# A change to a kernel

A Trainium2 kernel in raw Bass. Each change is traced through the code before it is run; then its result is given, and at the end why.

## The inputs

The reference program's inputs, by name, type and shape:

~~~text
x: float32 [6250, 256]
src: int32 [106250]
dst: int32 [106250]
edge_type_16: int32 [106250]
edge_weight1: float32 [106250, 1]
L0_gnn_weight: float32 [16, 256, 256]
L0_gnn_gate_weight: float32 [16, 256, 1]
L0_ffn_router_w: float32 [8, 256]
L0_ffn_w1: float32 [8, 256, 256]
L0_ffn_b1: float32 [8, 256]
L0_ffn_w2: float32 [8, 256, 256]
L0_ffn_b2: float32 [8, 256]
~~~

## The kernel

This version passes the check below. Parts that the changes do not touch are left out, as marked.

~~~python
import concourse.bass as bass
from concourse import mybir
from contextlib import ExitStack
FP32 = mybir.dt.float32
I32 = mybir.dt.int32
ALU = mybir.AluOpType
ACT = mybir.ActivationFunctionType
AX = mybir.AxisListType
N, E, R, F = 6250, 106250, 16, 256
P = 128
KH = F // P
EXP = 8
TILES = -(-N // P)
LAST_ROWS = N - (TILES - 1) * P
BATCH = 2 * P
BATCHES = -(-N // BATCH)
NPAD = BATCHES * BATCH
GROUP = 4 * P
GPI = 8
GROUPS = -(-E // GROUP)
ROUNDS = GROUPS // GPI
FULL = E // GROUP
REST = E - FULL * GROUP
WIN = 128
AGGW = NPAD + WIN
THIRD = (8, 16)
SLOTS = 4
EPS = 1e-5
RSQRT_MAGIC = float(0x5F3759DF)
assert GROUPS == ROUNDS * GPI and P < FULL < 2 * P
class Chain:
    def __init__(self, engine, sem, base=0):
        self.engine, self.sem, self.base, self.n = engine, sem, base, 0
    def __call__(self, instruction):
        instruction.then_inc(self.sem, 1)
        self.n += 1
        self.engine.wait_ge(self.sem, self.base + self.n)
def build(nc, x, src, dst, etype, eweight, gw, ggate, router, w1, b1, w2, b2, out):
    assert GPI * 4 * F == R * F * 2
    table = nc.dram_tensor("message_table", (N * R, F), FP32, kind="Internal").ap()
    group_dram = nc.dram_tensor("group_numbers", (2 * P, 2), FP32, kind="Internal").ap()
    ctx = ExitStack()
    with ctx:
        def sb(name, shape, dt=FP32):
            return ctx.enter_context(nc.sbuf_tensor(name, shape, dt))
        def sem(name):
            return ctx.enter_context(nc.semaphore(name))
        res = sb("res", [P, 2 * BATCHES, F])
# ... lines 49 to 54 left out
        w1s = sb("w1s", [P, EXP, KH, F])
        w2s = sb("w2s", [P, EXP, KH, F])
        b2s = sb("b2s", [EXP, F])
# ... lines 58 to 77 left out
        S = sb("S", [P, SLOTS, 4, WIN])
        red = sb("red", [P, 2])
        span = sb("span", [P, 2, 2])
        acc = sb("acc", [P, 2, F])
        grow = acc[0:1, :, :].rearrange("o u f -> o (u f)").rearrange("o (g k) -> o g k", k=2)
        scan = sb("scan", [1, 2, 64])
        half = sb("half", [1, 2, GPI // 2 * ROUNDS])
        low_tab = sb("low_tab", [1, GROUPS], I32)
        extra_tab = sb("extra_tab", [1, ROUNDS], I32)
        ready_tab = sb("ready_tab", [1, 64], I32)
        aggS = hT[:, :, :, :].rearrange("p u h q -> p (u h q)").rearrange("p (h n) -> p h n", h=KH)
        tokS = hn
        xT = sb("xT", [P, KH, BATCH])
        hid = sb("hid", [P, 2, KH, BATCH])
        lg = sb("lg", [P, 2, EXP])
        pr = sb("pr", [P, 2, EXP])
        comb = sb("comb", [P, 2, EXP])
        cmp = sb("cmp", [P, 2, EXP, EXP])
        cmp2 = sb("cmp2", [P, 2, EXP, EXP])
        lower = sb("lower", [P, EXP, EXP])
        col = sb("col", [P, 2])
        combT = sb("combT", [EXP, 2, P])
        bank = [ctx.enter_context(nc.psum_tensor(f"bank{n}", [P, 512], FP32)) for n in range(8)]
        x_in = [sem(f"x_in{n}") for n in range(5)]
        small_in, b2_in, raw_in, grow_in = sem("small_in"), sem("b2_in"), sem("raw_in"), sem("grow_in")
# ... lines 103 to 123 left out
        relu_ok, agg_tr, tok_chain, tok_ok, tok_tr, xT_ok = (
            sem("relu_ok"), sem("agg_tr"), sem("tok_chain"), sem("tok_ok"), sem("tok_tr"), sem("xT_ok"))
        logit_mm, exp_ready, exp_ok, route_chain = (
            sem("logit_mm"), sem("exp_ready"), sem("exp_ok"), sem("route_chain"))
        comb_ok = sem("comb_ok")
        comb_tr, combT_ok, bias_mm, acc_init = sem("comb_tr"), sem("combT_ok"), sem("bias_mm"), sem("acc_init")
        h_mm, hid_ok, y_mm, y_added = sem("h_mm"), sem("hid_ok"), sem("y_mm"), sem("y_added")
        out_done, acc_free = sem("out_done"), sem("acc_free")
        hold = sem("hold")
        block = ctx.enter_context(nc.Block())
        @block.sync
        def _(sp):
            def load_x(n, t0, t1):
                sp.dma_start(res[:, t0:t1, :], x[t0 * P:t1 * P, :].rearrange("(t p) f -> p t f", p=P)
                             ).then_inc(x_in[n], 16)
# ... lines 139 to 162 left out
            sp.wait_ge(res_zero, 1)
            sp.dma_start(res[0:LAST_ROWS, TILES - 1, :], x[(TILES - 1) * P:N, :]).then_inc(x_in[4], 16)
            sp.dma_start(b2s[:, :], b2).then_inc(b2_in, 16)
            def write_half(slot, q2, node, count, rows_n=P):
                sp.wait_ge(evac_act, count)
                sp.wait_ge(evac_dve, count)
                span_ = R * F // 2
                dstv = table[bass.ds(node * R, rows_n * R), :].rearrange("(n r) f -> n (r f)", r=R)
                sp.dma_start(dstv[:, q2 * span_:(q2 + 1) * span_], rows[0:rows_n, slot, q2 * span_:(q2 + 1) * span_]
                             ).then_inc(table_out[slot], 16)
            def write_tiles(i0, i1):
                with sp.Fori(i0, i1) as i:
                    write_half(0, 0, i * (2 * P), i * 8 + 4)
                    write_half(0, 1, i * (2 * P), i * 8 + 6)
                    write_half(1, 0, i * (2 * P) + P, i * 8 + 8)
                    sp.wait_ge(table_out[0], i * 32 + 32)
                    sp.sem_inc(rows_free, 1)
                    write_half(1, 1, i * (2 * P) + P, i * 8 + 10)
                    sp.wait_ge(table_out[1], i * 32 + 32)
                    sp.sem_inc(rows_free, 1)
# ... lines 183 to 190 left out
            write_half(0, 1, (TILES - 1) * P, (TILES - 1) * 4 + 6, LAST_ROWS)
            sent = sp.alloc_register("sent")
            sp.reg_mov(sent, 0)
            sp.sem_inc(acc_free, 1)
            sp.wait_ge(tabs_ok, 1)
            with sp.Fori(0, ROUNDS) as i:
                lo = sp.value_load(ready_tab[0:1, bass.ds(i, 1)], min_val=0, max_val=BATCHES)
                hi = sp.value_load(ready_tab[0:1, bass.ds(i + 1, 1)], min_val=0, max_val=BATCHES)
                first = sp.snap((lo < 1) * 1 + lo, min_val=0, max_val=BATCHES)
                with sp.If(first < hi):
                    with sp.Fori(first, hi):
                        b = sp.snap(sent, min_val=0, max_val=BATCHES - 2)
                        sp.wait_ge(y_added, b * (2 * EXP) + (2 * EXP + 2))
                        sp.dma_start(out[bass.ds(b * BATCH, BATCH), :].rearrange("(u p) f -> p u f", p=P),
                                     acc[:, :, :]).then_inc(out_done, 16)
                        sp.wait_ge(out_done, b * 16 + 16)
                        sp.sem_inc(acc_free, 1)
                        sp.reg_add(sent, sent, 1)
            sp.wait_ge(y_added, BATCHES * 2 * EXP + 2)
            left = N - (BATCHES - 1) * BATCH
            for u in range(2):
                n0 = (BATCHES - 1) * BATCH + u * P
                n1 = min(n0 + P, N)
                if n1 > n0:
                    sp.dma_start(out[n0:n1, :], acc[0:n1 - n0, u, :]).then_inc(out_done, 16)
            sp.wait_ge(out_done, 16 * (BATCHES - 1) + 16 * (-(-left // P)))
        @block.gpsimd
        def _(pool):
            chain = Chain(pool, pool_chain)
            chain(pool.memset(small[:, :], 0.0))
            pool.sem_inc(small_zero, 1)
            chain(pool.memset(ident[:, :], 0.0))
            pool.affine_select(out=ident[:, :], in_=ident[:, :], compare_op=ALU.not_equal, fill=1.0, base=0,
                               pattern=[[-1, P]], channel_multiplier=1).then_inc(ident_ok, 1)
            pool.memset(raw[:, 0, 1, :].bitcast(I32), 0)
            pool.memset(raw[:, 1, 1, :].bitcast(I32), NPAD - 1)
            pool.memset(raw[:, 2, 1, :].bitcast(I32), 0)
            pool.memset(raw[:, 3, 1, :], 0.0).then_inc(raw_zero, 1)
            pool.iota(iotai[:, :], pattern=[[1, WIN]], base=0, channel_multiplier=0).then_inc(iota_ok, 1)
            pool.wait_ge(iota_ok, 1)
            pool.tensor_copy(iota[:, :], iotai[:, :]).then_inc(iota_ok, 1)
            chain(pool.memset(lower[:, :, :], 1.0))
            chain(pool.affine_select(out=lower[:, :, :], in_=lower[:, :, :], compare_op=ALU.is_gt, fill=0.0, base=0,
                                     pattern=[[1, EXP], [-1, EXP]], channel_multiplier=0))
            pool.wait_ge(span_ok, 1)
            chain(pool.tensor_copy(raw[:, 1, :, :], raw[:, 1, :, :].bitcast(I32)))
            for b in range(2):
                chain(pool.tensor_scalar(raw[:, 1, b, :], raw[:, 1, b, :], span[:, b, 0:1], None, ALU.subtract))
            chain(pool.tensor_scalar(raw[:, 0, :, :], raw[:, 0, :, :].bitcast(I32), float(R), None, ALU.mult))
            chain(pool.tensor_copy(raw[:, 2, :, :], raw[:, 2, :, :].bitcast(I32)))
            pool.tensor_tensor(raw[:, 0, :, :], raw[:, 0, :, :], raw[:, 2, :, :], ALU.add
                               ).then_inc(edges_ok, 1)
            pool.dma_start(group_dram.rearrange("(b q) k -> q b k", q=P), span[:, :, :]).then_inc(span_out, 16)
            pool.wait_ge(span_out, 16)
            pool.dma_start(grow[:, :, :], group_dram.rearrange("(o g) k -> o g k", o=1)).then_inc(grow_in, 16)
            pool.wait_ge(edge_ev[0], 3)
            pool.wait_ge(edge_ev[1], 3)
            pool.wait_ge(table_out[0], 32 * (TILES // 2 + 1))
            pool.wait_ge(table_out[1], 32 * (TILES // 2))
            pool.sem_inc(hold, 1)
            passes = pool.alloc_register("passes")
            pool.reg_mov(passes, 0)
            with pool.Fori(0, ROUNDS // 2) as i:
                for h in range(2):
                    extra = pool.value_load(extra_tab[0:1, bass.ds(i * 2 + h, 1)], min_val=0, max_val=NPAD // WIN)
                    p = pool.snap(passes, min_val=0, max_val=1 << 20)
                    pool.wait_ge(seg_mm, p * GPI + 1)
                    pool.sem_inc(hold, 1)
                    pool.tensor_copy(idx[:, h, :], keyT[:, bass.ds(i * (2 * GPI) + h * GPI, GPI), :].rearrange("p g j -> p (g j)")
                                     ).then_inc(idx_ok, 1)
                    pool.wait_ge(idx_ok, i * 2 + (h + 1))
                    for r in range(GPI):
                        pool.wait_ge(seg_mm, p * GPI + (r + 1))
                        pool.sem_inc(turn_free, 1)
                        for j in range(4):
                            pool.indirect_dma_start(
                                out=ring[:, r * 4 + j, :], out_offset=None, in_=table[:, :],
                                in_offset=bass.IndirectOffsetOnAxis(ap=idx[:, h, r * 4 + j:r * 4 + j + 1], axis=0),
                            ).then_inc(gathered[r], 16)
                    pool.reg_add(passes, passes, extra + 1)
        @block.scalar
        def _(act):
# ... lines 273 to 278 left out
            def copy_hT(u, t):
                act.wait_ge(tr_done, t + 3)
                act.wait_ge(mm_done, t * 8 + 8)
                act.activation(hT[:, u, :, :], bank[4 + u][:, 0:KH * P].rearrange("p (h q) -> p h q", h=KH), ACT.Copy
                               ).then_inc(hT_ok, 1)
            def gates_and_rows(u, t):
                act.wait_ge(gate_mm, t + 1)
                act.wait_ge(rows_free, t + 1)
                act.activation(gate[:, u, :], bank[6][:, 0:R], ACT.Sigmoid).then_inc(gate_ok, 1)
                act.wait_ge(gate_ok, t + 2)
                for k in range(4):
# ... lines 290 to 297 left out
            def part1(i0, i1):
                with act.Fori(i0, i1) as i:
                    copy_hT(1, i * 2 + 1)
                    gates_and_rows(0, i * 2)
                    copy_hT(0, i * 2 + 2)
                    gates_and_rows(1, i * 2 + 1)
            part1(0, THIRD[1])
            for n, dst_ in ((0, keyT), (2, relT), (4, wT)):
                act.wait_ge(edge_tr, n + 1)
                act.activation(dst_[:, 0:P, :].rearrange("p g j -> p j g"),
                               bank[7][:, :].rearrange("p (j g) -> p j g", j=4), ACT.Copy).then_inc(edge_ev[0], 1)
            part1(THIRD[1], TILES // 2)
            gates_and_rows(0, TILES - 1)
            act.sem_inc(hid_ok, 2)
            act.wait_ge(tabs_ok, 1)
            done = act.alloc_register("batches")
            act.reg_mov(done, 0)
            mixed = act.alloc_register("mixed")
            act.reg_mov(mixed, 0)
            def experts(b):
                for e in range(EXP):
                    act.wait_ge(h_mm, b * EXP + (e + 1))
                    act.wait_ge(y_mm, b * EXP + (e + 1))
                    for h in range(KH):
                        ins = act.activation(hid[:, e % 2, h, :], bank[2 + e % 2][:, h * BATCH:(h + 1) * BATCH],
                                             ACT.Gelu, bias=smallT[:, 0, 64 + e * KH + h:65 + e * KH + h])
                    ins.then_inc(hid_ok, 1)
            with act.Fori(0, ROUNDS) as i:
                lo = act.value_load(ready_tab[0:1, bass.ds(i, 1)], min_val=0, max_val=BATCHES)
                hi = act.value_load(ready_tab[0:1, bass.ds(i + 1, 1)], min_val=0, max_val=BATCHES)
                with act.If(lo < hi):
                    with act.Fori(lo, hi):
                        f = act.snap(done, min_val=0, max_val=BATCHES - 1)
                        with act.If(f > 0):
# ... lines 332 to 334 left out
                        act.activation(xT[:, :, :], bank[6][:, :].rearrange("p (h n) -> p h n", h=KH), ACT.Copy
                                       ).then_inc(xT_ok, 1)
                        act.wait_ge(exp_ready, f + 1)
                        act.activation(pr[:, :, :], lg[:, :, :], ACT.Exp).then_inc(exp_ok, 1)
                        act.reg_add(done, done, 1)
            experts(BATCHES - 1)
        @block.vector
        def _(dve):
            dve.sem_inc(evac_dve, 2)
            dve.memset(res[:, TILES - 1:2 * BATCHES, :], 0.0).then_inc(res_zero, 1)
            def rstd_of(chain, width):
                v, y, t = var[:, 0:width], rstd[:, 0:width], tmp[:, 0:width]
                chain(dve.tensor_scalar(v, mv[:, 0:width, 1], EPS, None, ALU.add))
                chain(dve.tensor_scalar(ybits[:, 0:width], v.bitcast(I32), 1, None, ALU.arith_shift_right))
                chain(dve.tensor_scalar(y.bitcast(I32), ybits[:, 0:width], -1.0, RSQRT_MAGIC, ALU.mult, ALU.add))
                for _ in range(3):
                    chain(dve.tensor_tensor(t, y, y, ALU.mult))
                    chain(dve.tensor_tensor(t, t, v, ALU.mult))
                    chain(dve.tensor_scalar(t, t, -0.5, 1.5, ALU.mult, ALU.add))
                    chain(dve.tensor_tensor(y, y, t, ALU.mult))
            def stats(chain, tile):
                for u in range(2):
                    dve.sem_inc(hold, 1)
                    chain(dve.bn_stats(stat[:, u, :], tile(u)))
                for u in range(2):
                    dve.sem_inc(hold, 1)
                    chain(dve.bn_aggr(mv[:, u, :], stat[:, u, :]))
                rstd_of(chain, 2)
            def norm_pair(chain, t):
                for u in range(2):
                    dve.wait_ge(tr_done, t + (1 + u))
                    dve.sem_inc(hold, 1)
                    dve.tensor_scalar(hn[:, u, :], res[:, bass.ds(t + u, 1), :].rearrange("p o f -> p (o f)"),
                                      mv[:, u, 0:1], rstd[:, u:u + 1], ALU.subtract, ALU.mult).then_inc(ln_pair, 1)
            def rows_of(t):
                return lambda u: res[:, bass.ds(t + u, 1), :].rearrange("p o f -> p (o f)")
            def evacuate(u, t, k):
                q = 2 * k + 1
                dve.wait_ge(mm_done, t * 8 + (q + 17))
                dve.tensor_tensor(rows[:, u, 2 * q * F:(2 * q + 2) * F].rearrange("p (r f) -> p r f", r=2),
                                  bank[q % 4][:, :].rearrange("p (r f) -> p r f", r=2),
                                  gate[:, u, 2 * q:2 * q + 2].unsqueeze(2).to_broadcast([P, 2, F]), ALU.mult
                                  ).then_inc(evac_dve, 1)
            LINKS = 4 + 3 + 12
# ... lines 379 to 400 left out
            dve.wait_ge(raw_in, 12 * 16)
            dve.tensor_reduce(span[:, :, 0], raw[:, 1, :, :].bitcast(I32), AX.X, ALU.min).then_inc(span_ok2, 1)
            dve.tensor_reduce(red[:, :], raw[:, 1, :, :].bitcast(I32), AX.X, ALU.max).then_inc(span_ok2, 1)
            dve.wait_ge(span_ok2, 2)
            dve.tensor_tensor(span[:, :, 1], red[:, :], span[:, :, 0], ALU.subtract).then_inc(span_ok, 1)
            dve.wait_ge(x_in[2], 16)
            dve.wait_ge(x_in[3], 16)
            part1(THIRD[0], THIRD[1])
            chain = Chain(dve, tab_chain)
            dve.wait_ge(grow_in, 16)
            lows, spans = grow[0:1, 0:GROUPS, 0], grow[0:1, 0:GROUPS, 1]
            chain(dve.tensor_copy(low_tab[0:1, :], lows))
            def over_groups(v, k, op):
                a = v.rearrange("o (r g) -> o r g", g=GPI)
                n = GPI // 2
                dst_ = half[0:1, k, :].rearrange("o (r g) -> o r g", g=n)
                chain(dve.tensor_tensor(dst_, a[:, :, 0:n], a[:, :, n:2 * n], op))
                while n > 1:
                    n //= 2
                    chain(dve.tensor_tensor(dst_[:, :, 0:n], dst_[:, :, 0:n], dst_[:, :, n:2 * n], op))
                return dst_[:, :, 0]
            widest = over_groups(spans, 0, ALU.max)
            chain(dve.tensor_scalar(extra_tab[0:1, :], widest, 1.0 / WIN, 0.5 / WIN - 0.5, ALU.mult, ALU.add))
            lowest = over_groups(lows, 1, ALU.min)
            chain(dve.memset(scan[0:1, :, :], float(NPAD)))
            chain(dve.tensor_copy(scan[0:1, 0, 0:ROUNDS - 1], lowest[:, 1:ROUNDS]))
            step, k = 1, 0
            while step < ROUNDS:
                chain(dve.tensor_tensor(scan[0:1, 1 - k, 0:ROUNDS], scan[0:1, k, 0:ROUNDS],
                                         scan[0:1, k, step:step + ROUNDS], ALU.min))
                step, k = 2 * step, 1 - k
            chain(dve.memset(ready_tab[0:1, :], 0))
            chain(dve.tensor_scalar(ready_tab[0:1, 1:1 + ROUNDS], scan[0:1, k, 0:ROUNDS], 1.0 / BATCH,
                                     0.5 / BATCH - 0.5, ALU.mult, ALU.add))
            dve.sem_inc(tabs_ok, 1)
            for n, dst_ in ((1, keyT), (3, relT), (5, wT)):
                dve.wait_ge(edge_tr, n + 1)
                dve.tensor_copy(dst_[:, P:GROUPS, :].rearrange("p g j -> p j g"),
                                bank[6][:, :].rearrange("p (j g) -> p j g", j=4)[:, :, 0:GROUPS - P]).then_inc(edge_ev[1], 1)
            dve.wait_ge(x_in[4], 16)
            part1(THIRD[1], TILES // 2)
# ... lines 442 to 447 left out
            dve.sem_inc(added, 2)
            dve.sem_inc(shifted, 1)
            dve.sem_inc(y_added, 2)
            dve.wait_ge(tabs_ok, 1)
            dve.wait_ge(iota_ok, 2)
            dve.wait_ge(edge_ev[0], 3)
            dve.wait_ge(edge_ev[1], 3)
            dve.wait_ge(agg_zero, 1)
            passes = dve.alloc_register("passes")
            done = dve.alloc_register("batches")
            base = dve.alloc_register("base")
            lows_r = [dve.alloc_register(f"low{r}") for r in range(GPI)]
            dve.reg_mov(passes, 0)
            dve.reg_mov(done, 0)
            mixed = dve.alloc_register("mixed")
            dve.reg_mov(mixed, 0)
            def experts(b):
                dve.wait_ge(bias_mm, b + 1)
                dve.wait_ge(acc_free, b + 1)
                dve.tensor_tensor(acc[:, :, :], bank[7][:, :].rearrange("p (u f) -> p u f", u=2),
                                  res[:, bass.ds(b * 2, 2), :], ALU.add).then_inc(acc_init, 1)
                dve.wait_ge(acc_init, b + 1)
                for e in range(EXP):
                    dve.wait_ge(y_mm, b * EXP + (e + 3))
                    for u in range(2):
                        dve.wait_ge(y_added, b * (2 * EXP) + (2 * e + u + 1))
                        dve.scalar_tensor_tensor(acc[:, u, :], bank[4 + e % 2][:, u * F:(u + 1) * F],
                                                 comb[:, u, e:e + 1], acc[:, u, :], ALU.mult, ALU.add
                                                 ).then_inc(y_added, 1)
            TOK_LINKS = 1 + LINKS
            ROUTE_LINKS = 2 + 2 + 5 + 5
            def tokens(f):
                c = Chain(dve, tok_chain, f * TOK_LINKS)
                pair = res[:, bass.ds(f * 2, 2), :]
                dve.wait_ge(agg_tr, f + 2)
                chain_in = dve.tensor_tensor(pair, bank[6][:, :].rearrange("p (u f) -> p u f", u=2), pair, ALU.add)
                c(chain_in)
                stats(c, rows_of(f * 2))
                for u in range(2):
                    dve.tensor_scalar(tokS[:, u, :], rows_of(f * 2)(u), mv[:, u, 0:1], rstd[:, u:u + 1],
                                      ALU.subtract, ALU.mult).then_inc(tok_ok, 1)
                assert c.n == TOK_LINKS
                dve.wait_ge(tok_ok, f * 3 + 2)
                dve.tensor_tensor(pair, pair, tokS[:, :, :], ALU.add).then_inc(tok_ok, 1)
            def route(f):
                c = Chain(dve, route_chain, f * ROUTE_LINKS)
                dve.wait_ge(logit_mm, f + 1)
                L = bank[7][:, 0:2 * EXP].rearrange("p (u e) -> p u e", u=2)
                c(dve.tensor_reduce(col[:, :], L, AX.X, ALU.max))
                dve.tensor_tensor(lg[:, :, :], L, col[:, :].unsqueeze(2).to_broadcast([P, 2, EXP]), ALU.subtract
                                  ).then_inc(exp_ready, 1)
                dve.wait_ge(exp_ok, f + 1)
                c(dve.tensor_reduce(col[:, :], pr[:, :, :], AX.X, ALU.add))
                c(dve.reciprocal(col[:, :], col[:, :]))
                c(dve.tensor_tensor(pr[:, :, :], pr[:, :, :], col[:, :].unsqueeze(2).to_broadcast([P, 2, EXP]), ALU.mult))
                pj = pr[:, :, :].unsqueeze(2).to_broadcast([P, 2, EXP, EXP])
                pe_ = pr[:, :, :].unsqueeze(3).to_broadcast([P, 2, EXP, EXP])
                low_ = lower[:, :, :].unsqueeze(1).to_broadcast([P, 2, EXP, EXP])
                c(dve.tensor_tensor(cmp[:, :, :, :], pj, pe_, ALU.is_gt))
                c(dve.tensor_tensor(cmp2[:, :, :, :], pj, pe_, ALU.is_equal))
                c(dve.tensor_tensor(cmp2[:, :, :, :], cmp2[:, :, :, :], low_, ALU.mult))
                c(dve.tensor_tensor(cmp[:, :, :, :], cmp[:, :, :, :], cmp2[:, :, :, :], ALU.add))
                c(dve.tensor_reduce(lg[:, :, :], cmp[:, :, :, :], AX.X, ALU.add))
                c(dve.scalar_tensor_tensor(pr[:, :, :], lg[:, :, :], 1.5, pr[:, :, :], ALU.is_lt, ALU.mult))
                c(dve.tensor_reduce(col[:, :], pr[:, :, :], AX.X, ALU.add))
                c(dve.tensor_scalar(col[:, :], col[:, :], 1e-12, None, ALU.max))
                c(dve.reciprocal(col[:, :], col[:, :]))
                dve.wait_ge(y_added, f * (2 * EXP) + 2)
                dve.wait_ge(comb_tr, f + 1)
                c(dve.tensor_tensor(comb[:, :, :], pr[:, :, :], col[:, :].unsqueeze(2).to_broadcast([P, 2, EXP]), ALU.mult))
                assert c.n == ROUTE_LINKS, c.n
                dve.sem_inc(comb_ok, 1)
            def combT_copy(b):
                dve.wait_ge(comb_tr, b + 2)
                dve.tensor_copy(combT[:, :, :], bank[7][0:EXP, 0:2 * P].rearrange("e (u p) -> e u p", u=2)
                                ).then_inc(combT_ok, 1)
            with dve.Fori(0, ROUNDS) as i:
                extra = dve.value_load(extra_tab[0:1, bass.ds(i, 1)], min_val=0, max_val=NPAD // WIN)
                dve.load(lows_r, low_tab[0:1, bass.ds(i * GPI, GPI)])
                with dve.Fori(0, extra + 1) as w:
                    p = dve.snap(passes, min_val=0, max_val=1 << 20)
                    for r in range(GPI + 1):
                        if r < GPI:
                            g = i * GPI + r
                            dve.wait_ge(shifted, p + 1)
                            dve.wait_ge(seg_mm, p * GPI + (r + 1 + GPI - SLOTS))
                            dve.sem_inc(hold, 1)
                            for j in range(4):
# ... lines 536 to 539 left out
                            ins.then_inc(S_ok, 1)
                        if r >= 1:
                            s = r - 1
                            low_ = dve.snap(lows_r[s], min_val=0, max_val=NPAD - 1)
                            dve.reg_alu(base, low_ + w * WIN, NPAD, ALU.min)
                            to = dve.snap(base, min_val=0, max_val=NPAD)
                            dve.wait_ge(seg_mm, p * GPI + (s + GPI + 1))
                            dve.wait_ge(added, p * GPI + (s + 2))
                            window = aggv[:, :, bass.ds(to, WIN)]
                            dve.tensor_tensor(window, window,
                                              bank[s % 2][:, 0:KH * WIN].rearrange("p (h n) -> p h n", h=KH), ALU.add
                                              ).then_inc(added, 1)
                    dve.wait_ge(S_ok, p * GPI + GPI)
                    dve.sem_inc(hold, 1)
                    moved = relT[:, bass.ds(i * GPI, GPI), :]
                    dve.tensor_scalar(moved, moved, float(WIN), None, ALU.subtract).then_inc(shifted, 1)
                    dve.reg_add(passes, passes, 1)
                lo = dve.value_load(ready_tab[0:1, bass.ds(i, 1)], min_val=0, max_val=BATCHES)
                hi = dve.value_load(ready_tab[0:1, bass.ds(i + 1, 1)], min_val=0, max_val=BATCHES)
                with dve.If(lo < hi):
                    with dve.Fori(lo, hi):
                        f = dve.snap(done, min_val=0, max_val=BATCHES - 1)
                        dve.wait_ge(added, dve.snap(passes, min_val=0, max_val=1 << 20) * GPI + 2)
                        dve.wait_ge(agg_tr, f + 1)
                        dve.sem_inc(hold, 1)
                        dve.tensor_scalar(aggS[:, :, :], aggv[:, :, bass.ds(f * BATCH, BATCH)], 0.0, None, ALU.max
                                          ).then_inc(relu_ok, 1)
                        with dve.If(f > 0):
                            combT_copy(dve.snap(mixed, min_val=0, max_val=BATCHES - 2))
                        tokens(f)
                        with dve.If(f > 0):
                            experts(dve.snap(mixed, min_val=0, max_val=BATCHES - 2))
                            dve.reg_add(mixed, mixed, 1)
                        route(f)
                        dve.reg_add(done, done, 1)
            combT_copy(BATCHES - 1)
            experts(BATCHES - 1)
        @block.tensor
        def _(pe):
# ... lines 579 to 585 left out
            def transposes(u, t):
                pe.wait_ge(ln_pair, t + 1)
                pe.wait_ge(hT_ok, t + 1)
                for h in range(KH):
                    ins = pe.transpose(bank[4 + u][:, h * P:(h + 1) * P], hn[:, u, h * P:(h + 1) * P], ident[:, :])
                ins.then_inc(tr_done, 1)
# ... lines 592 to 607 left out
            def part1(i0, i1):
                with pe.Fori(i0, i1) as i:
                    transposes(1, i * 2 + 1)
                    messages(0, i * 2)
                    transposes(0, i * 2 + 2)
                    messages(1, i * 2 + 1)
# ... lines 614 to 637 left out
            done = pe.alloc_register("batches")
            pe.reg_mov(passes, 0)
            pe.reg_mov(done, 0)
            mixed = pe.alloc_register("mixed")
            pe.reg_mov(mixed, 0)
            def combine_T(b):
                pe.wait_ge(comb_ok, b + 1)
                for u in range(2):
                    ins = pe.transpose(bank[7][0:EXP, u * P:(u + 1) * P], comb[:, u, :], ident[:, :])
                ins.then_inc(comb_tr, 1)
            def experts(b):
                def hidden(e):
                    pe.wait_ge(hid_ok, b * EXP + (e + 1))
                    for m in range(KH):
                        for h in range(KH):
                            ins = pe.matmul(bank[2 + e % 2][:, m * BATCH:(m + 1) * BATCH],
                                            w1s[:, e, h, m * P:(m + 1) * P], xT[:, h, :], start=h == 0, stop=h == KH - 1)
                    ins.then_inc(h_mm, 1)
                def project(e):
                    pe.wait_ge(hid_ok, b * EXP + (e + 3))
                    pe.wait_ge(y_added, b * (2 * EXP) + max(2 * e, 1))
                    for u in range(2):
                        for m in range(KH):
                            ins = pe.matmul(bank[4 + e % 2][:, u * F:(u + 1) * F], hid[:, e % 2, m, u * P:(u + 1) * P],
                                            w2s[:, e, m, :], start=m == 0, stop=m == KH - 1)
                    ins.then_inc(y_mm, 1)
                hidden(0)
                pe.wait_ge(combT_ok, b + 1)
                for u in range(2):
                    ins = pe.matmul(bank[7][:, u * F:(u + 1) * F], combT[:, u, :], b2s[:, :], start=True, stop=True)
                ins.then_inc(bias_mm, 1)
                for e in range(EXP):
                    if e + 1 < EXP:
                        hidden(e + 1)
                    project(e)
            with pe.Fori(0, ROUNDS) as i:
                extra = pe.value_load(extra_tab[0:1, bass.ds(i, 1)], min_val=0, max_val=NPAD // WIN)
                with pe.Fori(0, extra + 1):
                    p = pe.snap(passes, min_val=0, max_val=1 << 20)
                    for r in range(GPI):
                        pe.wait_ge(gathered[r], i * 64 + 64)
                        pe.wait_ge(S_ok, p * GPI + (r + 1))
                        pe.wait_ge(added, p * GPI + (r + 1))
                        for h in range(KH):
                            for j in range(4):
                                ins = pe.matmul(bank[r % 2][:, h * WIN:(h + 1) * WIN], ring[:, r * 4 + j, h * P:(h + 1) * P],
                                                S[:, r % SLOTS, j, :], start=j == 0, stop=j == 3)
                        ins.then_inc(seg_mm, 1)
                    pe.reg_add(passes, passes, 1)
                lo = pe.value_load(ready_tab[0:1, bass.ds(i, 1)], min_val=0, max_val=BATCHES)
                hi = pe.value_load(ready_tab[0:1, bass.ds(i + 1, 1)], min_val=0, max_val=BATCHES)
                with pe.If(lo < hi):
                    with pe.Fori(lo, hi):
                        f = pe.snap(done, min_val=0, max_val=BATCHES - 1)
                        with pe.If(f > 0):
                            combine_T(pe.snap(mixed, min_val=0, max_val=BATCHES - 2))
                        pe.wait_ge(relu_ok, f + 1)
                        for u in range(2):
                            for h in range(KH):
# ... lines 697 to 706 left out
                                                   tokS[:, u, h * P:(h + 1) * P], ident[:, :])
                        ins.then_inc(tok_tr, 1)
                        pe.wait_ge(xT_ok, f + 1)
                        for u in range(2):
                            for h in range(KH):
                                ins = pe.matmul(bank[7][:, u * EXP:(u + 1) * EXP], xT[:, h, u * P:(u + 1) * P],
                                                routerT[:, h, :], start=h == 0, stop=h == KH - 1)
                        ins.then_inc(logit_mm, 1)
                        pe.reg_add(done, done, 1)
            combine_T(BATCHES - 1)
            experts(BATCHES - 1)
_INPUTS = ["x", "src", "dst", "edge_type_16", "edge_weight1", "L0_gnn_weight", "L0_gnn_gate_weight",
           "L0_ffn_router_w", "L0_ffn_w1", "L0_ffn_b1", "L0_ffn_w2", "L0_ffn_b2"]
def kernel(**inputs):
    import numpy as np
    import concourse.bacc as bacc
    from concourse import mybir as mb
    from concourse.bass_utils import run_bass_kernel_spmd as run
    nc = bacc.Bacc("TRN2", target_bir_lowering=False, num_devices=1)
    arrays = {"in_" + k: np.ascontiguousarray(inputs[k]) for k in _INPUTS}
    args = [nc.dram_tensor(k, a.shape, mb.dt.from_np(a.dtype), kind="ExternalInput").ap() for k, a in arrays.items()]
    args.append(nc.dram_tensor("out", (N, F), mb.dt.float32, kind="ExternalOutput").ap())
    build(nc, *args)
    return run(nc, [arrays], core_ids=[0]).results[0]["out"]
~~~

## The check

Each version is built for the chip and then run in the instruction-level simulator with its race detector on. The run must end, and the outputs must be finite and agree with the reference within bounds. A version can fail by a data race, a semaphore race, a deadlock, NaN or inf, wrong values, a read of memory that it has not written, or a refusal by the build. The simulator fills memory that was never written with NaN and refuses most reads of bytes that still belong to an earlier tile.

## Change 1, to the kernel above

~~~diff
--- before.py
+++ after.py
@@ -82,20 +82,20 @@
         grow = acc[0:1, :, :].rearrange("o u f -> o (u f)").rearrange("o (g k) -> o g k", k=2)
         scan = sb("scan", [1, 2, 64])
         half = sb("half", [1, 2, GPI // 2 * ROUNDS])
-        low_tab = sb("low_tab", [1, GROUPS], I32)
-        extra_tab = sb("extra_tab", [1, ROUNDS], I32)
-        ready_tab = sb("ready_tab", [1, 64], I32)
+        tab = sb("tab", [1, ROUNDS, 4 + GPI], I32)
         aggS = hT[:, :, :, :].rearrange("p u h q -> p (u h q)").rearrange("p (h n) -> p h n", h=KH)
         tokS = hn
         xT = sb("xT", [P, KH, BATCH])
         hid = sb("hid", [P, 2, KH, BATCH])
         lg = sb("lg", [P, 2, EXP])
         pr = sb("pr", [P, 2, EXP])
+        rank = sb("rank", [P, 2, EXP])
         comb = sb("comb", [P, 2, EXP])
         cmp = sb("cmp", [P, 2, EXP, EXP])
         cmp2 = sb("cmp2", [P, 2, EXP, EXP])
         lower = sb("lower", [P, EXP, EXP])
         col = sb("col", [P, 2])
+        top = sb("top", [P, 2])
         combT = sb("combT", [EXP, 2, P])
         bank = [ctx.enter_context(nc.psum_tensor(f"bank{n}", [P, 512], FP32)) for n in range(8)]
         x_in = [sem(f"x_in{n}") for n in range(5)]
@@ -125,11 +125,16 @@
             sem("relu_ok"), sem("agg_tr"), sem("tok_chain"), sem("tok_ok"), sem("tok_tr"), sem("xT_ok"))
         logit_mm, exp_ready, exp_ok, route_chain = (
             sem("logit_mm"), sem("exp_ready"), sem("exp_ok"), sem("route_chain"))
-        comb_ok = sem("comb_ok")
-        comb_tr, combT_ok, bias_mm, acc_init = sem("comb_tr"), sem("combT_ok"), sem("bias_mm"), sem("acc_init")
+        comb_ok, top_ok = sem("comb_ok"), sem("top_ok")
+        comb_tr, combT_ok, bias_mm, acc_done = sem("comb_tr"), sem("combT_ok"), sem("bias_mm"), sem("acc_done")
         h_mm, hid_ok, y_mm, y_added = sem("h_mm"), sem("hid_ok"), sem("y_mm"), sem("y_added")
         out_done, acc_free = sem("out_done"), sem("acc_free")
         hold = sem("hold")
+        def round_numbers(engine, i, registers):
+            engine.load(registers, tab[0:1, bass.ds(i, 1), 0:len(registers)].rearrange("o r k -> o (r k)"))
+            return (engine.snap(registers[0], min_val=0, max_val=NPAD // WIN),
+                    engine.snap(registers[1], min_val=0, max_val=BATCHES),
+                    engine.snap(registers[2], min_val=0, max_val=BATCHES))
         block = ctx.enter_context(nc.Block())
         @block.sync
         def _(sp):
@@ -191,22 +196,22 @@
             write_half(0, 1, (TILES - 1) * P, (TILES - 1) * 4 + 6, LAST_ROWS)
             sent = sp.alloc_register("sent")
             sp.reg_mov(sent, 0)
+            row = [sp.alloc_register(f"row{k}") for k in range(4)]
             sp.sem_inc(acc_free, 1)
             sp.wait_ge(tabs_ok, 1)
             with sp.Fori(0, ROUNDS) as i:
-                lo = sp.value_load(ready_tab[0:1, bass.ds(i, 1)], min_val=0, max_val=BATCHES)
-                hi = sp.value_load(ready_tab[0:1, bass.ds(i + 1, 1)], min_val=0, max_val=BATCHES)
+                _, lo, hi = round_numbers(sp, i, row)
                 first = sp.snap((lo < 1) * 1 + lo, min_val=0, max_val=BATCHES)
                 with sp.If(first < hi):
                     with sp.Fori(first, hi):
                         b = sp.snap(sent, min_val=0, max_val=BATCHES - 2)
-                        sp.wait_ge(y_added, b * (2 * EXP) + (2 * EXP + 2))
+                        sp.wait_ge(acc_done, b + 1)
                         sp.dma_start(out[bass.ds(b * BATCH, BATCH), :].rearrange("(u p) f -> p u f", p=P),
                                      acc[:, :, :]).then_inc(out_done, 16)
                         sp.wait_ge(out_done, b * 16 + 16)
                         sp.sem_inc(acc_free, 1)
                         sp.reg_add(sent, sent, 1)
-            sp.wait_ge(y_added, BATCHES * 2 * EXP + 2)
+            sp.wait_ge(acc_done, BATCHES)
             left = N - (BATCHES - 1) * BATCH
             for u in range(2):
                 n0 = (BATCHES - 1) * BATCH + u * P
@@ -252,7 +257,8 @@
             pool.reg_mov(passes, 0)
             with pool.Fori(0, ROUNDS // 2) as i:
                 for h in range(2):
-                    extra = pool.value_load(extra_tab[0:1, bass.ds(i * 2 + h, 1)], min_val=0, max_val=NPAD // WIN)
+                    extra = pool.value_load(tab[0:1, bass.ds(i * 2 + h, 1), 0:1].rearrange("o r k -> o (r k)"),
+                                            min_val=0, max_val=NPAD // WIN)
                     p = pool.snap(passes, min_val=0, max_val=1 << 20)
                     pool.wait_ge(seg_mm, p * GPI + 1)
                     pool.sem_inc(hold, 1)
@@ -312,6 +318,7 @@
             act.wait_ge(tabs_ok, 1)
             done = act.alloc_register("batches")
             act.reg_mov(done, 0)
+            row = [act.alloc_register(f"row{k}") for k in range(4)]
             mixed = act.alloc_register("mixed")
             act.reg_mov(mixed, 0)
             def experts(b):
@@ -323,8 +330,7 @@
                                              ACT.Gelu, bias=smallT[:, 0, 64 + e * KH + h:65 + e * KH + h])
                     ins.then_inc(hid_ok, 1)
             with act.Fori(0, ROUNDS) as i:
-                lo = act.value_load(ready_tab[0:1, bass.ds(i, 1)], min_val=0, max_val=BATCHES)
-                hi = act.value_load(ready_tab[0:1, bass.ds(i + 1, 1)], min_val=0, max_val=BATCHES)
+                _, lo, hi = round_numbers(act, i, row)
                 with act.If(lo < hi):
                     with act.Fori(lo, hi):
                         f = act.snap(done, min_val=0, max_val=BATCHES - 1)
@@ -409,7 +415,8 @@
             chain = Chain(dve, tab_chain)
             dve.wait_ge(grow_in, 16)
             lows, spans = grow[0:1, 0:GROUPS, 0], grow[0:1, 0:GROUPS, 1]
-            chain(dve.tensor_copy(low_tab[0:1, :], lows))
+            chain(dve.memset(tab[0:1, :, :], 0))
+            chain(dve.tensor_copy(tab[0:1, :, 4:4 + GPI], lows.rearrange("o (r g) -> o r g", g=GPI)))
             def over_groups(v, k, op):
                 a = v.rearrange("o (r g) -> o r g", g=GPI)
                 n = GPI // 2
@@ -420,7 +427,7 @@
                     chain(dve.tensor_tensor(dst_[:, :, 0:n], dst_[:, :, 0:n], dst_[:, :, n:2 * n], op))
                 return dst_[:, :, 0]
             widest = over_groups(spans, 0, ALU.max)
-            chain(dve.tensor_scalar(extra_tab[0:1, :], widest, 1.0 / WIN, 0.5 / WIN - 0.5, ALU.mult, ALU.add))
+            chain(dve.tensor_scalar(tab[0:1, :, 0], widest, 1.0 / WIN, 0.5 / WIN - 0.5, ALU.mult, ALU.add))
             lowest = over_groups(lows, 1, ALU.min)
             chain(dve.memset(scan[0:1, :, :], float(NPAD)))
             chain(dve.tensor_copy(scan[0:1, 0, 0:ROUNDS - 1], lowest[:, 1:ROUNDS]))
@@ -429,9 +436,9 @@
                 chain(dve.tensor_tensor(scan[0:1, 1 - k, 0:ROUNDS], scan[0:1, k, 0:ROUNDS],
                                          scan[0:1, k, step:step + ROUNDS], ALU.min))
                 step, k = 2 * step, 1 - k
-            chain(dve.memset(ready_tab[0:1, :], 0))
-            chain(dve.tensor_scalar(ready_tab[0:1, 1:1 + ROUNDS], scan[0:1, k, 0:ROUNDS], 1.0 / BATCH,
-                                     0.5 / BATCH - 0.5, ALU.mult, ALU.add))
+            for at, count, c in ((0, ROUNDS, 2), (1, ROUNDS - 1, 1)):
+                chain(dve.tensor_scalar(tab[0:1, at:ROUNDS, c], scan[0:1, k, 0:count], 1.0 / BATCH,
+                                        0.5 / BATCH - 0.5, ALU.mult, ALU.add))
             dve.sem_inc(tabs_ok, 1)
             for n, dst_ in ((1, keyT), (3, relT), (5, wT)):
                 dve.wait_ge(edge_tr, n + 1)
@@ -456,26 +463,29 @@
             passes = dve.alloc_register("passes")
             done = dve.alloc_register("batches")
             base = dve.alloc_register("base")
-            lows_r = [dve.alloc_register(f"low{r}") for r in range(GPI)]
+            row = [dve.alloc_register(f"row{k}") for k in range(4 + GPI)]
             dve.reg_mov(passes, 0)
             dve.reg_mov(done, 0)
             mixed = dve.alloc_register("mixed")
             dve.reg_mov(mixed, 0)
             def experts(b):
-                dve.wait_ge(bias_mm, b + 1)
                 dve.wait_ge(acc_free, b + 1)
-                dve.tensor_tensor(acc[:, :, :], bank[7][:, :].rearrange("p (u f) -> p u f", u=2),
-                                  res[:, bass.ds(b * 2, 2), :], ALU.add).then_inc(acc_init, 1)
-                dve.wait_ge(acc_init, b + 1)
                 for e in range(EXP):
                     dve.wait_ge(y_mm, b * EXP + (e + 3))
                     for u in range(2):
                         dve.wait_ge(y_added, b * (2 * EXP) + (2 * e + u + 1))
+                        before = rows_of(b * 2)(u) if e == 0 else acc[:, u, :]
+                        if e == 0:
+                            dve.sem_inc(hold, 1)
                         dve.scalar_tensor_tensor(acc[:, u, :], bank[4 + e % 2][:, u * F:(u + 1) * F],
-                                                 comb[:, u, e:e + 1], acc[:, u, :], ALU.mult, ALU.add
+                                                 comb[:, u, e:e + 1], before, ALU.mult, ALU.add
                                                  ).then_inc(y_added, 1)
+                dve.wait_ge(bias_mm, b + 1)
+                dve.wait_ge(y_added, b * (2 * EXP) + (2 * EXP + 2))
+                dve.tensor_tensor(acc[:, :, :], acc[:, :, :], bank[7][:, :].rearrange("p (u f) -> p u f", u=2), ALU.add
+                                  ).then_inc(acc_done, 1)
             TOK_LINKS = 1 + LINKS
-            ROUTE_LINKS = 2 + 2 + 5 + 5
+            ROUTE_LINKS = 2 + 6 + 5
             def tokens(f):
                 c = Chain(dve, tok_chain, f * TOK_LINKS)
                 pair = res[:, bass.ds(f * 2, 2), :]
@@ -489,13 +499,15 @@
                 assert c.n == TOK_LINKS
                 dve.wait_ge(tok_ok, f * 3 + 2)
                 dve.tensor_tensor(pair, pair, tokS[:, :, :], ALU.add).then_inc(tok_ok, 1)
+            def shift_logits(f):
+                dve.wait_ge(logit_mm, f + 1)
+                L = bank[7][:, 0:2 * EXP].rearrange("p (u e) -> p u e", u=2)
+                dve.tensor_reduce(top[:, :], L, AX.X, ALU.max).then_inc(top_ok, 1)
+                dve.wait_ge(top_ok, f + 1)
+                dve.tensor_tensor(lg[:, :, :], L, top[:, :].unsqueeze(2).to_broadcast([P, 2, EXP]), ALU.subtract
+                                  ).then_inc(exp_ready, 1)
             def route(f):
                 c = Chain(dve, route_chain, f * ROUTE_LINKS)
-                dve.wait_ge(logit_mm, f + 1)
-                L = bank[7][:, 0:2 * EXP].rearrange("p (u e) -> p u e", u=2)
-                c(dve.tensor_reduce(col[:, :], L, AX.X, ALU.max))
-                dve.tensor_tensor(lg[:, :, :], L, col[:, :].unsqueeze(2).to_broadcast([P, 2, EXP]), ALU.subtract
-                                  ).then_inc(exp_ready, 1)
                 dve.wait_ge(exp_ok, f + 1)
                 c(dve.tensor_reduce(col[:, :], pr[:, :, :], AX.X, ALU.add))
                 c(dve.reciprocal(col[:, :], col[:, :]))
@@ -507,8 +519,8 @@
                 c(dve.tensor_tensor(cmp2[:, :, :, :], pj, pe_, ALU.is_equal))
                 c(dve.tensor_tensor(cmp2[:, :, :, :], cmp2[:, :, :, :], low_, ALU.mult))
                 c(dve.tensor_tensor(cmp[:, :, :, :], cmp[:, :, :, :], cmp2[:, :, :, :], ALU.add))
-                c(dve.tensor_reduce(lg[:, :, :], cmp[:, :, :, :], AX.X, ALU.add))
-                c(dve.scalar_tensor_tensor(pr[:, :, :], lg[:, :, :], 1.5, pr[:, :, :], ALU.is_lt, ALU.mult))
+                c(dve.tensor_reduce(rank[:, :, :], cmp[:, :, :, :], AX.X, ALU.add))
+                c(dve.scalar_tensor_tensor(pr[:, :, :], rank[:, :, :], 1.5, pr[:, :, :], ALU.is_lt, ALU.mult))
                 c(dve.tensor_reduce(col[:, :], pr[:, :, :], AX.X, ALU.add))
                 c(dve.tensor_scalar(col[:, :], col[:, :], 1e-12, None, ALU.max))
                 c(dve.reciprocal(col[:, :], col[:, :]))
@@ -522,8 +534,7 @@
                 dve.tensor_copy(combT[:, :, :], bank[7][0:EXP, 0:2 * P].rearrange("e (u p) -> e u p", u=2)
                                 ).then_inc(combT_ok, 1)
             with dve.Fori(0, ROUNDS) as i:
-                extra = dve.value_load(extra_tab[0:1, bass.ds(i, 1)], min_val=0, max_val=NPAD // WIN)
-                dve.load(lows_r, low_tab[0:1, bass.ds(i * GPI, GPI)])
+                extra, lo, hi = round_numbers(dve, i, row)
                 with dve.Fori(0, extra + 1) as w:
                     p = dve.snap(passes, min_val=0, max_val=1 << 20)
                     for r in range(GPI + 1):
@@ -540,7 +551,7 @@
                             ins.then_inc(S_ok, 1)
                         if r >= 1:
                             s = r - 1
-                            low_ = dve.snap(lows_r[s], min_val=0, max_val=NPAD - 1)
+                            low_ = dve.snap(row[4 + s], min_val=0, max_val=NPAD - 1)
                             dve.reg_alu(base, low_ + w * WIN, NPAD, ALU.min)
                             to = dve.snap(base, min_val=0, max_val=NPAD)
                             dve.wait_ge(seg_mm, p * GPI + (s + GPI + 1))
@@ -554,8 +565,6 @@
                     moved = relT[:, bass.ds(i * GPI, GPI), :]
                     dve.tensor_scalar(moved, moved, float(WIN), None, ALU.subtract).then_inc(shifted, 1)
                     dve.reg_add(passes, passes, 1)
-                lo = dve.value_load(ready_tab[0:1, bass.ds(i, 1)], min_val=0, max_val=BATCHES)
-                hi = dve.value_load(ready_tab[0:1, bass.ds(i + 1, 1)], min_val=0, max_val=BATCHES)
                 with dve.If(lo < hi):
                     with dve.Fori(lo, hi):
                         f = dve.snap(done, min_val=0, max_val=BATCHES - 1)
@@ -565,13 +574,15 @@
                         dve.tensor_scalar(aggS[:, :, :], aggv[:, :, bass.ds(f * BATCH, BATCH)], 0.0, None, ALU.max
                                           ).then_inc(relu_ok, 1)
                         with dve.If(f > 0):
-                            combT_copy(dve.snap(mixed, min_val=0, max_val=BATCHES - 2))
+                            route(dve.snap(mixed, min_val=0, max_val=BATCHES - 2))
                         tokens(f)
                         with dve.If(f > 0):
+                            combT_copy(dve.snap(mixed, min_val=0, max_val=BATCHES - 2))
                             experts(dve.snap(mixed, min_val=0, max_val=BATCHES - 2))
                             dve.reg_add(mixed, mixed, 1)
-                        route(f)
+                        shift_logits(f)
                         dve.reg_add(done, done, 1)
+            route(BATCHES - 1)
             combT_copy(BATCHES - 1)
             experts(BATCHES - 1)
         @block.tensor
@@ -638,6 +649,7 @@
             done = pe.alloc_register("batches")
             pe.reg_mov(passes, 0)
             pe.reg_mov(done, 0)
+            row = [pe.alloc_register(f"row{k}") for k in range(4)]
             mixed = pe.alloc_register("mixed")
             pe.reg_mov(mixed, 0)
             def combine_T(b):
@@ -645,14 +657,17 @@
                 for u in range(2):
                     ins = pe.transpose(bank[7][0:EXP, u * P:(u + 1) * P], comb[:, u, :], ident[:, :])
                 ins.then_inc(comb_tr, 1)
+            def hidden(b, e):
+                pe.wait_ge(hid_ok, b * EXP + (e + 1))
+                for m in range(KH):
+                    for h in range(KH):
+                        ins = pe.matmul(bank[2 + e % 2][:, m * BATCH:(m + 1) * BATCH],
+                                        w1s[:, e, h, m * P:(m + 1) * P], xT[:, h, :], start=h == 0, stop=h == KH - 1)
+                ins.then_inc(h_mm, 1)
+            def first_experts(b):
+                hidden(b, 0)
+                hidden(b, 1)
             def experts(b):
-                def hidden(e):
-                    pe.wait_ge(hid_ok, b * EXP + (e + 1))
-                    for m in range(KH):
-                        for h in range(KH):
-                            ins = pe.matmul(bank[2 + e % 2][:, m * BATCH:(m + 1) * BATCH],
-                                            w1s[:, e, h, m * P:(m + 1) * P], xT[:, h, :], start=h == 0, stop=h == KH - 1)
-                    ins.then_inc(h_mm, 1)
                 def project(e):
                     pe.wait_ge(hid_ok, b * EXP + (e + 3))
                     pe.wait_ge(y_added, b * (2 * EXP) + max(2 * e, 1))
@@ -661,17 +676,18 @@
                             ins = pe.matmul(bank[4 + e % 2][:, u * F:(u + 1) * F], hid[:, e % 2, m, u * P:(u + 1) * P],
                                             w2s[:, e, m, :], start=m == 0, stop=m == KH - 1)
                     ins.then_inc(y_mm, 1)
-                hidden(0)
-                pe.wait_ge(combT_ok, b + 1)
-                for u in range(2):
-                    ins = pe.matmul(bank[7][:, u * F:(u + 1) * F], combT[:, u, :], b2s[:, :], start=True, stop=True)
-                ins.then_inc(bias_mm, 1)
+                combine_T(b)
                 for e in range(EXP):
-                    if e + 1 < EXP:
-                        hidden(e + 1)
                     project(e)
+                    if e + 2 < EXP:
+                        hidden(b, e + 2)
+                    if e == 3:
+                        pe.wait_ge(combT_ok, b + 1)
+                        for u in range(2):
+                            ins = pe.matmul(bank[7][:, u * F:(u + 1) * F], combT[:, u, :], b2s[:, :], start=True, stop=True)
+                        ins.then_inc(bias_mm, 1)
             with pe.Fori(0, ROUNDS) as i:
-                extra = pe.value_load(extra_tab[0:1, bass.ds(i, 1)], min_val=0, max_val=NPAD // WIN)
+                extra, lo, hi = round_numbers(pe, i, row)
                 with pe.Fori(0, extra + 1):
                     p = pe.snap(passes, min_val=0, max_val=1 << 20)
                     for r in range(GPI):
@@ -684,13 +700,11 @@
                                                 S[:, r % SLOTS, j, :], start=j == 0, stop=j == 3)
                         ins.then_inc(seg_mm, 1)
                     pe.reg_add(passes, passes, 1)
-                lo = pe.value_load(ready_tab[0:1, bass.ds(i, 1)], min_val=0, max_val=BATCHES)
-                hi = pe.value_load(ready_tab[0:1, bass.ds(i + 1, 1)], min_val=0, max_val=BATCHES)
                 with pe.If(lo < hi):
                     with pe.Fori(lo, hi):
                         f = pe.snap(done, min_val=0, max_val=BATCHES - 1)
                         with pe.If(f > 0):
-                            combine_T(pe.snap(mixed, min_val=0, max_val=BATCHES - 2))
+                            first_experts(pe.snap(mixed, min_val=0, max_val=BATCHES - 2))
                         pe.wait_ge(relu_ok, f + 1)
                         for u in range(2):
                             for h in range(KH):
@@ -713,7 +727,7 @@
                                                 routerT[:, h, :], start=h == 0, stop=h == KH - 1)
                         ins.then_inc(logit_mm, 1)
                         pe.reg_add(done, done, 1)
-            combine_T(BATCHES - 1)
+            first_experts(BATCHES - 1)
             experts(BATCHES - 1)
 _INPUTS = ["x", "src", "dst", "edge_type_16", "edge_weight1", "L0_gnn_weight", "L0_gnn_gate_weight",
            "L0_ffn_router_w", "L0_ffn_w1", "L0_ffn_b1", "L0_ffn_w2", "L0_ffn_b2"]
~~~

### Trace

1. The hunks, in order.
 - `low_tab`, `extra_tab` and `ready_tab` become one `tab` [1, 26, 12] I32; `rank` and `top` are new.
 - `acc_init` becomes `acc_done`, `top_ok` is new, and `round_numbers` loads three numbers per round.
 - SP waits on `acc_done` instead of `y_added`. Pool, ACT, DVE and PE read `tab`.
 - The DVE table build fills columns 0, 1, 2 and 4..11.
 - DVE `experts` starts `acc` from `res` at e = 0 and adds bank 7 at the end.
 - `route` loses its head to `shift_logits`, and ranks go into `rank`. The DVE loop order becomes relu, route(f-1), tokens(f), combT_copy(f-1), experts(f-1), shift_logits(f).
 - On PE, hidden 0 and 1 move into `first_experts`, `combine_T` moves into `experts`, and the bias matmul follows project(3).

2. Table values. GROUPS = 208, ROUNDS = 26, BATCHES = 25. The old table had ready[0] = 0 and ready[i+1] = scan[i]. In the new one column 2, rows 0..25, takes scan 0..25 (the old hi). Column 1, rows 1..25, takes scan 0..24 (the old lo), and row 0 keeps the memset's 0. Column 0 is the old extra. Columns 4..11 are lows regrouped by 8, so `row[4 + s]` equals the old `lows_r[s]`. Column 3 is written only by the memset, and the four-register load finds it there. Every link is chained, and `tabs_ok` is raised after the last wait. The readers SP, ACT and DVE wait on `tabs_ok`; Pool's and PE's leading waits fall partly in unprinted lines. The values match.

3. Do `lg`, `pr`, `col` and `top` survive the delayed route? shift_logits(f) writes `lg`, and ACT's Exp(f) reads it and writes `pr`. In trip f+1, route(f) waits `exp_ok` at f+1 before touching `pr`. shift_logits(f+1) follows route(f), so it overwrites `lg` only after Exp(f). Exp(f+1) needs `exp_ready`, issued after route(f), whose chained waits finish its `pr` reads. Ranks no longer use `lg`. `top` is written and waited on through `top_ok` f+1. These are ordered.

4. `hid_ok` counts. ACT starts it at 2. first_experts(0) needs 1 and then 2, both met. For b = 1 it needs 9 and 10, and 2 + 8 = 10 arrives after batch 0's last Gelu. hidden(b, e+2) needs b*8+e+3, the same value that project(e) has just awaited, so bank 2 + e%2 has been emptied by Gelu e. `xT` of batch b is overwritten by ACT only after its `experts(b)`, if the left-out lines 332 to 334 keep that call there. Gelu 7 waits for all eight hiddens, so no overwrite is early.

5. Can the new order deadlock? In trip f = 1, DVE raises `relu_ok`, and route(0) waits `exp_ok` 1, produced in trip 0. It raises `comb_ok` 1, and tokens(1) waits on the aggregate transposes. PE runs hidden 0 and 1, then waits `relu_ok` 2. PE's call to `experts` is in left-out lines 697 to 706. Whether it precedes or follows the token transposes, `comb_ok` has been raised before tokens(1). project(0) to project(3) need `y_added` up to b*16+6. The initial 2 leaves four DVE updates, for e = 0 and 1, which need y_mm of those projects only. combT_copy precedes DVE `experts`, so the `combT_ok` wait is met. No cycle appears on the printed lines.

6. The e = 0 read of `res`. tokens(b) writes the pair with `tok_ok`; PE's token transposes, `xT_ok` and `logit_mm` follow, and shift_logits(b) waits on `logit_mm`. The exact wait before PE's transposes is unprinted, though the chain is a trip old. `acc` of batch b-1 is released by SP through `acc_done`, out_done and `acc_free`. Two SBUF inputs and one PSUM input keep the scalar_tensor_tensor legal, with one tensor in PSUM.

7. Bank 7 has four uses per batch: logits, comb transpose, bias product and their reads. combine_T(b) follows `comb_ok`, which follows the logit reads of shift_logits(b). The bias product follows `combT_ok`, hence the copy. What holds logits(f) until the bias of f-1 has been read?
 The old code read bank 7 at the head of DVE `experts`, before any `y_added` of that batch, with an `acc_init` wait. project(2) then waited b*16+4, that is two updates past the initial 2, so PE could not pass without the bias having been read.
 The new read is `acc[:, :, :] + bank[7]`, issued after `y_added` reaches b*16+18, and it signals only `acc_done`.

8. Follow PE for f = 1, b = 0. Its last project(7) waits `y_added` 14, that is twelve DVE updates, e = 0..5. Four updates and the bias add remain on DVE. PE then reaches `pe.wait_ge(xT_ok, f + 1)` and writes `bank[7][:, u * EXP:(u + 1) * EXP]`, columns 0..15.
 `xT_ok` comes from ACT after its Gelus and the token transposes. Gelu 7 waits h_mm and y_mm 8, which against an initial 2 covers project(5). The token transposes depend on tokens(1), which DVE runs before experts(0). None of these comes after the bias add.

9. Could an unprinted line close it? After the bias add, DVE's next instruction is shift_logits' wait on `logit_mm`, which itself needs the logits. The only increment carried by the bias add is `acc_done`, a name that did not exist before, so an unchanged left-out line cannot wait on it. Directly downstream of it are only SP's `out_done` and `acc_free`; every printed wait on those is in SP and DVE, and nothing printed passes this bias add on to PE before the logits of batch f. `y_added`, even fully counted, precedes the bias add. The DVE read and the PE write are therefore unordered.

10. The memory and its consequence. Both cover all partitions and columns 0..15 of bank 7, so they share bytes as well as bank and quadrants. The Trainium skill's PSUM page states that a TensorE write meeting a VectorE read in one bank and quadrant is a collision that the hardware does not arbitrate. If the logits land first, 16 bias columns of token half 0 are also replaced. The pattern recurs for b = 0..23; only the final batch has no following logits.

11. Weighing. The tables, `hid_ok`, `acc` and the `pr`/`lg` lifetimes close. The missing order on bank 7 holds whatever the timing, and it arises in the first trip with f > 0. Wrong bias values are only the possible after-effect. The forecast is a data race between PE's logits matmul of batch f and DVE's bias addition of batch f-1.

Verdict before the run: it fails with a data race (chance of passing: 6 in 100).

### Result

The version failed with a data race.

~~~text
PsumBankConflict: PSUM bank conflict (core 0): PE WRITE(bank7) and the earlier DVE READ(bank7) both use PSUM bank 7, partitions 0-31, and nothing orders them: the earlier instruction is DVE instruction #951 and engine PE is only synchronized with DVE instructions through #946.
Prior Instruction I-2450 : DVE TensorTensor wait:S[y_added]>=R[DVE_tmp_2447] out=[dt.float32@acc_set:[[512, 128], [1, 512]]] in=[dt.float32@acc_set:[[512, 128], [1, 512]], dt.float32@bank7_set:[[512, 128], [1, 512]]] op=AluOpType.add  update:S[acc_done]++1
Current Instruction I-3187 :  PE Matmult wait:S[xT_ok]>=R[PE_tmp_3040] out=[dt.float32@bank7_set:[[512, 128], [1, 8]]] in=[dt.float32@smallT_set+32:[[256, 128], [1, 8]], dt.float32@xT_set:[[512, 128], [1, 128]]] start_tensor_calc=True stop_tensor_calc=False tile_size=(128, 128) tile_position=(0, 0) 
~~~

## Trying a fix

Steps 7 to 10 found this fault: DVE #951, I-2450, is the `acc_done` bias add reading bank 7; PE's I-3187, waiting on `xT_ok`, is the logits matmul; PE is synchronized only through #946. PE must wait for the previous batch's `acc_done` before writing logits.

~~~diff
--- before.py
+++ after.py
@@ -721,4 +721,5 @@
                                                    tokS[:, u, h * P:(h + 1) * P], ident[:, :])
                         ins.then_inc(tok_tr, 1)
+                        pe.wait_ge(acc_done, f)
                         pe.wait_ge(xT_ok, f + 1)
                         for u in range(2):
~~~

`acc_done` starts at 0 and gains one per batch, so `f` covers the adds of batches 0 to f-1, and trip 0 passes at once. DVE runs `experts(f-1)` before `shift_logits(f)`, so the add never needs these logits. SP already released `acc` of batch f-2. The risk is a deadlock if PE's unprinted `experts` call came after this wait, which is unlikely, or a second hidden race. The remaining printed counts close. Chance of passing: 88 in 100.

The patched version passed the check.

The run confirms that `pe.wait_ge(acc_done, f)` orders the logits after the previous bias add, and that the deadlock named as a risk does not occur; the patched version was not run on a chip. The patch cures the fault. It gives up the overlap of the logits matmul with DVE's last updates and bias add. The forecast guessed at PE's left-out `experts` call. No other place needs mending.

## Why change 1 failed

The rule, from the message and the Trainium skill's PSUM page, is that a TensorE write and a VectorE read of one bank and quadrant must be ordered. The hardware does not arbitrate, and colliding reads mostly return wrong data, so a chip is exposed to harm.

Before the change the bias read headed DVE `experts`. `project(2)` waited for updates that DVE issued only after its `acc_init` wait.

The trace in hindsight. The forecast was right, by the right cause. Steps 7 to 9 decided it.

Step 1 is false in "`round_numbers` loads three numbers per round": it loads `len(registers)` numbers, four on SP, ACT and PE and twelve on DVE, and returns three of them. Step 2 is false in "Pool's and PE's leading waits fall partly in unprinted lines" as to Pool: its block is printed whole, and `pool.wait_ge(edge_ev[1], 3)` needs DVE copies issued after the table chain. Step 9 is false in "DVE's next instruction is shift_logits' wait": `dve.reg_add(mixed, mixed, 1)` stands between, which orders nothing for PE.

Steps 4, 5, 6 and 8 leaned on left-out lines. The failing run settles the doubt about an unseen wait on bank 7, and the pass of the patched version shows no deadlock or second race behind it. No run showed the replaced bias columns of step 10; the wait in the patched version excludes them.

To carry over. When a PSUM read is moved later and given a new semaphore, find the wait by which the bank's next TensorE writer used to be held, and check that some wait still covers the read at its new place.
